# A change to a kernel

A Trainium2 kernel in raw Bass. Each change is traced through the code before it is run; then its result is given, and at the end why.

## The inputs

The reference program's inputs, by name, type and shape:

~~~text
L0_attn_x: float32 [1, 2048, 128]
L0_attn_wq: float32 [128, 128]
L0_attn_w_down: float32 [128, 64]
L0_attn_wk_up: float32 [64, 128]
L0_attn_wv_up: float32 [64, 128]
L0_attn_wo: float32 [128, 128]
L0_ffn_in_proj_w: float32 [384, 128]
L0_ffn_in_proj_b: float32 [384]
L0_ffn_out_proj_w: float32 [128, 128]
L0_ffn_out_proj_b: float32 [128]
L0_ffn_ln1_g: float32 [128]
L0_ffn_ln1_b: float32 [128]
L0_ffn_ln2_g: float32 [128]
L0_ffn_ln2_b: float32 [128]
L0_ffn_wg: float32 [128, 8]
L0_ffn_w1: float32 [8, 128, 512]
L0_ffn_b1: float32 [8, 512]
L0_ffn_w2: float32 [8, 512, 128]
L0_ffn_b2: float32 [8, 128]
~~~

## The kernel

This version passes the check below. Parts that the changes do not touch are left out, as marked.

~~~python
from contextlib import ExitStack
import numpy as np
import concourse.bass as bass
from concourse import mybir
from concourse.alu_op_type import AluOpType as ALU
ACT = mybir.ActivationFunctionType
AX = mybir.AxisListType.X
F32 = mybir.dt.float32
BF16 = mybir.dt.bfloat16
I32 = mybir.dt.int32
P = 128
D = 128
S = 2048
T = S // P
G = 4
GT = T // G
GW = GT * P
E = 8
FF = 512
FC = FF // P
CAP = S // E
H = 16
HD = D // H
NG = 4
GH = H // NG
PAGE = 32
PAGES = S // PAGE
EPS = 1e-5
SCALE = float(HD) ** -0.5
SAFE = 40.0
MASKED = -1e30
Q_PIECE = (2, 0, 0, 0, 1, 1)
K_PIECE = (0, 1, 0, 2, 0, 1)
HALF = P // 2
PAIRS = H // 2
SHIFT_ROW = len(Q_PIECE) * HD
MASK_ROW = SHIFT_ROW + 3
PER_TILE = P // PAGE
USED = MASK_ROW + GT * (PER_TILE - 1)
VW = HD + 1
VC = 32
assert USED <= HALF
def score_units(c):
    whole = [(0, 1), (2, 3)]
    units = []
    for j in range(GT * c):
        units.append([[[(h, j, GW * c, GW, 0)] for h in pair] for pair in whole])
    j, q = GT * c, GW * c
    units.append([[[(h, j, q, 4 * P, 0)] for h in pair] for pair in whole])
    units.append([[[(h, j + 1, q + P, 3 * P, 0), (h, j + 3, q + 3 * P, P, 3 * P)] for h in pair] for pair in whole])
    units.append([[[(h, j + 2, q + 2 * P, 2 * P, 0), (h + 2, j + 2, q + 2 * P, 2 * P, 2 * P)] for h in (0, 1)]])
    return units
BLOCKS = [(c, g) for c in range(G) for g in range(NG)]
GROUPS = [(k, group) for k, (c, _) in enumerate(BLOCKS) for group in score_units(c)]
UNITS = [(k, m, banks) for m, (k, group) in enumerate(GROUPS) for banks in group]
FIRST_UNIT = [min(n for n, unit in enumerate(UNITS) if unit[1] == m) for m in range(len(GROUPS))]
LAST_UNIT = [max(n for n, unit in enumerate(UNITS) if unit[1] == m) for m in range(len(GROUPS))]
LAST_GROUP = [max(m for m, group in enumerate(GROUPS) if group[0] == k) for k in range(len(BLOCKS))]
SLOTS = 3
PB = 8
OB = 2
LAG = 2
TE = GT * E
EARLY = G - 1
SLOT_AT = {1: (1, 3, 5), 2: (1, 3, 5, 9), 3: (1, 3, 6, 9, 12)}
SLOT_GROUPS = [min(m for m in range(len(GROUPS)) if GROUPS[m][0] == k) + at
               for k in range(NG, len(BLOCKS)) for at in SLOT_AT[BLOCKS[k][0]]]
EARLY_STEPS = [(step, i) for g in range(EARLY)
               for step, i in [(s, g) for s in "OAPCLRKB"] + [(s, t) for t in range(GT * g, GT * (g + 1)) for s in "HE"]]
assert len(SLOT_GROUPS) >= len(EARLY_STEPS)
EARLY_AT = list(zip(SLOT_GROUPS, EARLY_STEPS))
EARLY_BANK = {step: 7 - GROUPS[m][0] % OB for m, step in EARLY_AT}
EXP_AFTER = {LAST_UNIT[m] + SLOTS + 2: i for m, (step, i) in EARLY_AT if step == "L"}
ORDER = (
    {
        "pe": "A0 W0 A1 P0 P1 D0 C0 D1 D2 L0 A2 C1 P2 R0 A3 D3 P3 K0 D4 L1 D5 D6 D7 R1 H0 K1 C2 C3 B0 E0 E1 L2 "
              "E2 E3 B1 R2 E4 E5 K2 E6 E7 L3 B2 E8 E9 R3 E10 E11 K3 E12 E13 B3 E14 T0 E15 T1 T2 T3",
        "act": "A0 A1 M0 M1 C0 L0 A2 C1 A3 D0 K0 M2 L1 M3 D1 K1 C2 C3 B0 E0 E1 E2 L2 E3 B1 E4 E5 K2 V0 E6 E7 L3 "
               "B2 S0 E8 E9 E10 E11 K3 E12 V1 E13 B3 E14 T0 E15 V2 S1 T1 S2 T2 S3 T3",
        "dve": "X0 X1 W0 X2 P0 P1 X3 L0 R0 P2 K0 P3 L1 R1 D0 K1 H0 E0 E1 L2 E2 R2 E3 K2 Z0 E4 E5 F0 L3 E6 E7 R3 "
               "E8 E9 K3 Z1 E10 E11 E12 F1 E13 Z2 E14 E15 F2 Z3 F3",
        "pool": "X0 X1 X2 P0 P1 X3 D0 B0 B1 B2 B3 P2 P3 E0 E1 E2 E3 Z0 E4 E5 F0 E6 E7 E8 E9 Z1 E10 E11 E12 E13 Z2 "
                "F1 E14 E15 F2 Z3 F3",
    },
    {
        "pe": "O3 A3 P3 C3 L3 R3 K3 B3 E12 E13 E14 E15",
        "act": "A3 M3 C3 L3 K3 B3 E12 E13 E14 E15",
        "dve": "O3 X3 P3 L3 R3 K3 E12 E13 E14 E15 Z3 F3",
        "pool": "X3 P3 B3 E12 E13 E14 E15 Z3",
    },
)
def steps(n, engine):
    return [(word[0], int(word[1:])) for word in ORDER[n][engine].split()]
def build(nc, a, out):
    with ExitStack() as ctx:
        def sb(name, shape, dt=F32):
            return ctx.enter_context(nc.sbuf_tensor(name, shape, dt))
        def sem(name):
            return ctx.enter_context(nc.semaphore(name))
        ps = ctx.enter_context(nc.psum_tensor("ps", [P, 8, 512], F32))
        ident = sb("ident", [P, P])
        tri_bf = sb("tri_bf", [P, 2, P], BF16)
# ... lines 103 to 108 left out
        g1c = sb("g1c", [P, 2])
# ... lines 110 to 118 left out
        x_tm = sb("x_tm", [P, T, D])
        trio = sb("trio", [P, 3 * S])
        xT = trio[:, 0:S]
# ... lines 122 to 137 left out
        def rows(k):
            return arena[:, S * k:S * (k + 1)].rearrange("p (t d) -> p t d", d=D)
# ... lines 140 to 142 left out
        y1T = arena[:, 4 * S:5 * S], trio[:, S:2 * S]
# ... lines 144 to 183 left out
        piece_dram = nc.dram_tensor("piece_dram", [2, len(Q_PIECE), HD, 2, PAIRS, S], BF16).ap()
        shift_dram = nc.dram_tensor("shift_dram", [H, S], F32).ap()
        row_dram = nc.dram_tensor("row_dram", [H, S], BF16).ap()
        shift3_dram = nc.dram_tensor("shift3_dram", [3, H, S], BF16).ap()
# ... lines 188 to 194 left out
        ln_part, ln_stats, ln_var, ln_rstd, ln_offset, normed = ([sem(f"{n}_{kind}") for kind in ("rows", "ln1", "ln2", "attn")]
            for n in ("ln_part", "ln_stats", "ln_var", "ln_rstd", "ln_offset", "normed"))
        turned, copied = ([sem(f"{n}_{kind}") for kind in ("rows", "y1", "out", "attn")] for n in ("turned", "copied"))
        mha_mm, mha_read, logit_mm = sem("mha_mm"), sem("mha_read"), sem("logit_mm")
        max_ready, kept, high_mm, low_mm = (sem(n) for n in ("max_ready", "kept", "high_mm", "low_mm"))
        route, logit_sub, exp_ready, pick_ready, place_mm, coef_ready, coef_mm, coefT_ready = (sem(n) for n in
            ("route", "logit_sub", "exp_ready", "pick_ready", "place_mm", "coef_ready", "coef_mm", "coefT_ready"))
# ... lines 202 to 205 left out
        x_new = [sem(f"x_new_{after}") for after in ("ffn0", "attn", "ffn1")]
# ... lines 207 to 218 left out
        ROWS, LN1, LN2, ATTN = range(4)
        Y1, OUT = 1, 2
        CHAIN, BIAS, MISC = 4, 6, 7
        def cols(g):
            return slice(GW * g, GW * (g + 1))
        def bank_tiles(b):
            return ps[:, b, :].rearrange("p (t d) -> p t d", d=D)
        def rows_of(v, n=GT):
            return v.unsqueeze(1).to_broadcast([P, n, D])
        def group(g):
            return slice(GT * g, GT * (g + 1))
        def by_head(w):
            return w.rearrange("p (pair two d) -> p d two pair", two=2, d=HD)
        def by_half(w):
            return w.rearrange("p (d two pair) -> p d two pair", two=2, d=HD)
        def normed_groups(kind):
            return {ROWS: 0, LN2: G - 1}.get(kind, G)
        def base_rows(n, g):
            return base[n][:, GT * (g % 2):GT * (g % 2 + 1), :] if n else base[0][:, group(g), :]
        def base_tile(n, t):
            return base[n][:, t % (2 * GT) if n else t, :]
        SMALL, MHA, ROUTE, FOLD = 3, 6, 4, 2
        PACK_DMAS, SHIFT_DMAS = 4, 2
        STORE_DMAS = len(set(Q_PIECE))
        BOUNDS, BOUND_NORMS, BOUND_SHIFT = 7, 2, 5
        @block.sync
        def _(sp):
            def load_x(g):
                sp.dma_start(x_tm[:, group(g), :],
                             a["x"][cols(g), :].rearrange("(t p) d -> p t d", p=P)).then_inc(x_in[g], 16)
# ... lines 249 to 275 left out
            for side in range(2):
                for half in range(2):
                    src = a["template"][side].bitcast(BF16).unsqueeze(1).to_broadcast([USED - SHIFT_ROW, PAIRS, S])
                    sp.dma_start(packed[HALF * half + SHIFT_ROW:HALF * half + USED, side, :, :], src).then_inc(template_in, 16)
            def load_packed(from_pairs, pairs, where, done):
                for side in range(2):
                    for half in range(2):
                        src = piece_dram[side, :, :, half, from_pairs, where].rearrange("b d p n -> (b d) p n")
                        sp.dma_start(packed[HALF * half:HALF * half + SHIFT_ROW, side, pairs, where], src).then_inc(done, 16)
            def load_shift_row(g):
                sp.wait_ge(row_out, 16 * (g + 1))
                if g == 0:
                    sp.wait_ge(template_in, 16 * 2 * 2)
                for half in range(2):
                    at = HALF * half + SHIFT_ROW
                    sp.dma_start(packed[at:at + 1, 0, :, cols(g)],
                                 row_dram[PAIRS * half:PAIRS * (half + 1), cols(g)].unsqueeze(0)).then_inc(packed_in[g], 16)
            for g in range(G):
                for side, pieces in enumerate((Q_PIECE, K_PIECE)):
                    sp.wait_ge(low_piece, 2 * g + side + 1)
                    for k in range(3):
# ... lines 297 to 299 left out
                        src = piece[:, side, k, cols(g)].unsqueeze(1).to_broadcast([P, len(at), GW])
                        sp.dma_start(dst, src).then_inc(piece_out, 16)
                sp.wait_ge(piece_out, 16 * 2 * STORE_DMAS * (g + 1))
                load_packed(slice(0, PAIRS), slice(0, PAIRS), cols(g), packed_in[g])
                if g >= 1:
                    load_shift_row(g - 1)
                sp.wait_ge(bound, BOUNDS * g + BOUND_SHIFT)
                sp.dma_start(row_dram[:, cols(g)], shift_row[:, cols(g)]).then_inc(row_out, 16)
            load_shift_row(G - 1)
            sp.wait_ge(flag_ready, 1)
            beyond_safe = sp.value_load(flag[0:1, 0:1], min_val=0, max_val=H)
            with sp.If(beyond_safe > 0):
# ... lines 312 to 318 left out
                with sp.Fori(0, NG) as g:
# ... lines 320 to 322 left out
                    dst = shift_dram[bass.ds(g * GH, GH), :].rearrange("h (t p) -> (h t) p", p=P)
                    sp.dma_start(dst, topT[:, :]).then_inc(top_out, 16)
                sp.wait_ge(top_out, 16 + 16 * NG)
                for half in range(2):
# ... lines 327 to 339 left out
            for g in range(G):
                sp.wait_ge(x_new[2], g + 1)
                sp.dma_start(out[cols(g), :].rearrange("(t p) d -> p t d", p=P),
                             x_tm[:, GT * g:GT * (g + 1), :]).then_inc(stored, 16)
            sp.wait_ge(stored, 16 * G)
        @block.gpsimd
        def _(pool):
            def ln_rsqrt(kind, n, g):
                t, q, with_offset = group(g), G * n + g, g < normed_groups(kind)
                pool.wait_ge(ln_stats[kind], q + 1)
                pool.tensor_scalar(var_eps[:, t], mv[:, t, 1], EPS, None, ALU.add).then_inc(ln_var[kind], 1)
                if with_offset:
                    pool.tensor_scalar(neg_mean[:, t], mv[:, t, 0], -1.0, None, ALU.mult).then_inc(ln_offset[kind], 1)
                pool.wait_ge(ln_var[kind], q + 1)
                pool.tensor_tensor(rstd[:, t], var_eps[:, t], neg_half[:], ALU.pow).then_inc(ln_rstd[kind], 1)
                if with_offset:
                    pool.wait_ge(ln_rstd[kind], q + 1)
                    pool.wait_ge(ln_offset[kind], 2 * (normed_groups(kind) * n + g) + 1)
                    pool.tensor_tensor(offset[:, t], neg_mean[:, t], rstd[:, t], ALU.mult).then_inc(ln_offset[kind], 1)
            def add_bias(n, g):
                pool.wait_ge(x_new[1] if n else x_in[g], g + 1 if n else 16)
                pool.tensor_tensor(xb[n][:, group(g), :], x_tm[:, group(g), :], rows_of(lnb[:, 1, :]),
                                   ALU.add).then_inc(xb_ready, 1)
            def add_experts(n, t):
                k = T * n + t
# ... lines 365 to 368 left out
                pool.tensor_tensor(q, pair[n][:, t % 2, 0:2 * D], pair[n][:, t % 2, 2 * D:4 * D],
                                   ALU.add).then_inc(quad_ready, 1)
                pool.wait_ge(quad_ready, 2 * k + 1)
                pool.tensor_tensor(q[:, 0:D], q[:, 0:D], q[:, D:2 * D], ALU.add).then_inc(quad_ready, 1)
                pool.wait_ge(quad_ready, 2 * k + 2)
                if t % GT == 0:
                    pool.wait_ge(bias_read, G * n + t // GT + 1)
                pool.tensor_tensor(y[:, t, :], q[:, 0:D], base_tile(n, t), ALU.add).then_inc(z_ready, 1)
            def normalise(kind, n, g):
                pool.wait_ge(ln_offset[kind], 2 * (normed_groups(kind) * n + g) + 2)
                for t in range(GT * g, GT * (g + 1)):
                    ins = pool.tensor_scalar(y[:, t, :], y[:, t, :], rstd[:, t:t + 1], offset[:, t:t + 1], ALU.mult, ALU.add)
                ins.then_inc(normed[kind], 1)
            pool.memset(neg_half[:], -0.5).then_inc(prep_pool, 1)
            pool.wait_ge(prep_pool, 1)
            def feed_forward(n):
                for step, g in steps(n, "pool"):
                    if step == "X":
                        ln_rsqrt(ROWS, n, g)
                    elif step == "P":
                        ln_rsqrt(LN1, n, g)
                    elif step == "Z":
                        ln_rsqrt(LN2, n, g)
                    elif step == "F" and n == 0:
                        ln_rsqrt(ATTN, n, g)
                    elif step == "D":
                        pool.wait_ge(const_in, 16 * SMALL)
                        pool.tensor_scalar(lnb[:], lnb[:], 0.5, None, ALU.mult).then_inc(prep_pool, 1)
                        pool.wait_ge(prep_pool, 2)
                    elif step == "B":
                        add_bias(n, g)
                    elif step == "E":
                        add_experts(n, g)
            feed_forward(0)
            pool.memset(v_st[:, :, :, HD:VW], 1.0).then_inc(v_ones, 1)
            pool.wait_ge(piece_out, 16 * 2 * STORE_DMAS * G)
            for g in range(EARLY):
                ln_rsqrt(ROWS, 1, g)
                add_bias(1, g)
                ln_rsqrt(LN1, 1, g)
                normalise(LN1, 1, g)
                for t in range(GT * g, GT * (g + 1)):
                    add_experts(1, t)
                ln_rsqrt(LN2, 1, g)
                normalise(LN2, 1, g)
                pool.wait_ge(normed[LN2], EARLY + g + 1)
                pool.tensor_tensor(y[:, group(g), :], y[:, group(g), :], rows_of(lnb[:, 0, :]), ALU.mult).then_inc(z_part, 1)
                pool.wait_ge(z_part, G + g + 1)
                pool.wait_ge(xb_ready, G + g + 1)
                pool.tensor_tensor(x_tm[:, group(g), :], y[:, group(g), :], xb[1][:, group(g), :], ALU.add).then_inc(x_new[2], 1)
            feed_forward(1)
        @block.scalar
        def _(act):
            def normalise(kind, n, g, src, dst):
                act.wait_ge(ln_offset[kind], 2 * (normed_groups(kind) * n + g) + 2)
                for t in range(GT * g, GT * (g + 1)):
                    ins = nc.scalar.activation(dst[:, t, :], src[:, t, :], ACT.Identity,
                                               bias=offset[:, t:t + 1], scale=rstd[:, t:t + 1])
                ins.then_inc(normed[kind], 1)
            def copy_turned(kind, n, g, bank, dst):
                act.wait_ge(turned[kind], G * n + g + 1)
                nc.scalar.activation(dst[:, cols(g)], ps[:, bank, :], ACT.Copy).then_inc(copied[kind], 1)
            def gate_exp(n, g):
                act.wait_ge(logit_sub, G * n + g + 1)
                nc.scalar.activation(expo[n][:, group(g), :], logit[n][:, group(g), :], ACT.Exp).then_inc(exp_ready, 1)
            def feed_forward(n):
                for step, g in steps(n, "act"):
                    q, bank = G * n + g, CHAIN + g % 2
                    if step == "A":
                        copy_turned(ROWS, n, g, bank, xT)
                    elif step == "M":
                        normalise(LN1, n, g, y, y)
                    elif step == "C":
                        act.wait_ge(route_in, 16 * ROUTE)
                        act.wait_ge(turned[Y1], q + 1)
                        nc.scalar.activation(y1T[n][:, cols(g)], ps[:, bank, :], ACT.Identity,
                                             bias=g1c[:, 1:2], scale=g1c[:, 0:1]).then_inc(copied[Y1], 1)
                    elif step == "L":
                        gate_exp(n, g)
                    elif step == "D":
                        act.wait_ge(prep_mm, 4 + g)
                        nc.scalar.activation(w12[:, 512 * g:512 * (g + 1)], ps[:, g, :], ACT.Copy).then_inc(prep_act, 1)
                    elif step == "K":
                        act.wait_ge(coef_mm, q + 1)
                        nc.scalar.activation(coefT[:, g, :], ps[0:TE, MISC, P * (2 + g % 2):P * (3 + g % 2)],
                                             ACT.Copy).then_inc(coefT_ready, 1)
                    elif step == "B":
                        act.wait_ge(bias_mm, q + 1)
                        nc.scalar.activation(base_rows(n, g), bank_tiles(BIAS), ACT.Copy).then_inc(bias_read, 1)
                    elif step == "E":
                        t, k = g, T * n + g
                        act.wait_ge(high_mm, k + 1)
                        act.wait_ge(coef_ready, G * n + t // GT + 1)
                        if t >= 2:
                            act.wait_ge(pair_ready, k - 1)
                        for e in range(E // 2, E):
                            cut = slice(D * (e - E // 2), D * (e - E // 2 + 1))
                            ins = nc.scalar.activation(prod[n][:, t % 2, cut], ps[:, t % 2, cut], ACT.Copy,
                                                       scale=coef[n][:, t, e:e + 1])
                        ins.then_inc(high_ready, 1)
                    elif step == "V":
                        normalise(LN2, n, g, y, y)
                    elif step == "S":
                        normalise(ATTN, n, g, x_tm, xn)
                    elif step == "T":
                        copy_turned(ATTN, n, g, bank, xT)
            feed_forward(0)
            def take_values(g):
                act.wait_ge(v_mm, g + 1)
                nc.scalar.activation(v_st[:, group(g), :, 0:HD],
                                     ps[:, 4 * (g % 2) + 1, :].rearrange("p (t h d) -> p t h d", h=H, d=HD),
                                     ACT.Copy).then_inc(v_ready, 1)
            for w in range(2 * G + 1):
                if w < 2 * G:
                    act.wait_ge(rotated, w + 1)
                    nc.scalar.activation(piece[:, w % 2, 0, cols(w // 2)], rope[:, w % 2, 2, :],
                                         ACT.Copy).then_inc(high_piece, 1)
                    nc.scalar.activation(square[:, w, :], rope[:, w % 2, 2, :], ACT.Square).then_inc(squared, 1)
                if w >= 1:
                    act.wait_ge(rest_ready, w)
                    nc.scalar.activation(piece[:, (w - 1) % 2, 1, cols((w - 1) // 2)], rope[:, (w - 1) % 2, 3, :],
                                         ACT.Copy).then_inc(mid_piece, 1)
                if w >= 2 and w % 2 == 0:
                    take_values(w // 2 - 1)
            for n in range(len(UNITS)):
                act.wait_ge(score_mm, n + 1)
                if n >= PB:
                    act.wait_ge(pv_done, UNITS[n - PB][1] + 1)
                at = 2 * (n % SLOTS)
                nc.scalar.activation(pexp[:, n % PB, :], ps[:, at:at + 2, :].rearrange("p b n -> p (b n)"), ACT.Exp,
# ... lines 499 to 503 left out
        def _(dve):
            def ln_stats_of(kind, n, g, src):
                for t in range(GT * g, GT * (g + 1)):
                    ins = dve.bn_stats(stats[:, t, :], src[:, t, :])
                ins.then_inc(ln_part[kind], 1)
                dve.wait_ge(ln_part[kind], G * n + g + 1)
                for t in range(GT * g, GT * (g + 1)):
                    ins = dve.bn_aggr(mv[:, t, :], stats[:, t, :])
                ins.then_inc(ln_stats[kind], 1)
            def by_expert(bank, bank_cols, g):
                return ps[:, bank, bank_cols + TE * g:bank_cols + TE * (g + 1)].rearrange("p (t e) -> p t e", e=E)
            def over_experts(v, g):
                return v[:, group(g)].unsqueeze(2).to_broadcast([P, GT, E])
            def add_attention(g, bank):
                dve.wait_ge(out_mm, g + 1)
                dve.tensor_tensor(x_tm[:, group(g), :], x_tm[:, group(g), :], bank_tiles(bank), ALU.add).then_inc(x_new[1], 1)
            def row_stats(n, g):
                dve.wait_ge(x_new[1] if n else x_in[g], g + 1 if n else 16)
                ln_stats_of(ROWS, n, g, x_tm)
            def add_mha(n, g, bank):
                q = G * n + g
                dve.wait_ge(mha_mm, q + 1)
                dve.wait_ge(ln_rstd[ROWS], q + 1)
                if n == 0:
                    dve.wait_ge(prep_dve, 3)
                for t in range(GT * g, GT * (g + 1)):
                    ins = dve.scalar_tensor_tensor(y[:, t, :], ps[:, bank, D * (t % GT):D * (t % GT + 1)],
                                                   rstd[:, t:t + 1], b_mha[:], ALU.mult, ALU.add)
                ins.then_inc(mha_read, 1)
                dve.wait_ge(mha_read, q + 1)
                ln_stats_of(LN1, n, g, y)
            def sub_max(n, g, bank):
                q, tt = G * n + g, group(g)
                dve.wait_ge(logit_mm, q + 1)
                dve.tensor_reduce(row_max[:, tt], by_expert(bank, 0, g), AX, ALU.max).then_inc(max_ready, 1)
                dve.wait_ge(max_ready, q + 1)
                dve.tensor_tensor(logit[n][:, tt, :], by_expert(bank, 0, g), over_experts(row_max, g),
                                  ALU.subtract).then_inc(logit_sub, 1)
            def pick_expert(n, g):
                q, tt = G * n + g, group(g)
                if n == 0:
                    dve.wait_ge(route_in, 16 * ROUTE)
                dve.wait_ge(exp_ready, q + 1)
                dve.tensor_reduce(row_sum[:, tt], expo[n][:, tt, :], AX, ALU.add).then_inc(route, 1)
                dve.scalar_tensor_tensor(ranked[n][:, tt, :], expo[n][:, tt, :], 1.0, rank[:, tt, :],
                                         ALU.is_ge, ALU.mult).then_inc(route, 1)
                dve.wait_ge(route, 4 * q + 2)
                dve.tensor_reduce(row_pick[:, tt], ranked[n][:, tt, :], AX, ALU.max).then_inc(route, 1)
                dve.reciprocal(gate[:, tt], row_sum[:, tt]).then_inc(route, 1)
                dve.wait_ge(route, 4 * q + 4)
                dve.tensor_tensor(pick_bf[:, TE * g:TE * (g + 1)].rearrange("p (t e) -> p t e", e=E), ranked[n][:, tt, :],
                                  over_experts(row_pick, g), ALU.is_equal).then_inc(pick_ready, 1)
                dve.tensor_tensor(pick[:, tt, :], ranked[n][:, tt, :], over_experts(row_pick, g),
                                  ALU.is_equal).then_inc(pick_ready, 1)
            def keep_expert(n, g, bank):
                q, tt = G * n + g, group(g)
                dve.wait_ge(place_mm, q + 1)
                dve.wait_ge(pick_ready, 2 * q + 2)
                dve.scalar_tensor_tensor(pick[:, tt, :], by_expert(bank, P, g), float(CAP), pick[:, tt, :],
                                         ALU.is_le, ALU.mult).then_inc(kept, 1)
                dve.wait_ge(kept, q + 1)
                dve.tensor_tensor(coef[n][:, tt, :], pick[:, tt, :], over_experts(gate, g), ALU.mult).then_inc(coef_ready, 1)
                dve.wait_ge(coef_ready, q + 1)
            def low_experts(n, t, bank):
                k = T * n + t
                dve.wait_ge(low_mm, k + 1)
                dve.wait_ge(high_ready, k + 1)
                if t >= 2:
                    dve.wait_ge(quad_ready, 2 * (k - 2) + 1)
                for e in range(E // 2):
                    ins = dve.scalar_tensor_tensor(pair[n][:, t % 2, D * e:D * (e + 1)], ps[:, bank, D * e:D * (e + 1)],
                                                   coef[n][:, t, e:e + 1], prod[n][:, t % 2, D * e:D * (e + 1)],
                                                   ALU.mult, ALU.add)
                ins.then_inc(pair_ready, 1)
            def out_stats(n, g):
                dve.wait_ge(z_ready, T * n + GT * (g + 1))
                ln_stats_of(LN2, n, g, y)
            def feed_forward(n):
                for step, g in steps(n, "dve"):
# ... lines 583 to 603 left out
                    elif step == "D":
                        dve.wait_ge(fold_in, 16 * FOLD)
                        dve.wait_ge(prep_mm, 6)
                        dve.tensor_tensor(b12_cols, ps[:, 2, 0:E].unsqueeze(1).to_broadcast([P, GT, E]),
                                          b2_t.unsqueeze(1).to_broadcast([P, GT, E]), ALU.add).then_inc(prep_dve, 1)
                    elif step == "H":
                        dve.wait_ge(prep_mm, 7)
                        dve.wait_ge(const_in, 16 * SMALL)
                        dve.tensor_tensor(b12_big[:], ps[0:TE, 2, P:2 * P].unsqueeze(1).to_broadcast([TE, GT, D]),
                                          tile_is[:].unsqueeze(2).to_broadcast([TE, GT, D]), ALU.mult).then_inc(prep_dve, 1)
                        dve.wait_ge(prep_mm, 8)
                        dve.tensor_copy(by_half(wkv[:, 0, :]), by_head(ps[:, 3, 0:D]))
# ... lines 616 to 620 left out
                    elif step == "F":
                        if g < G - 1:
                            dve.wait_ge(normed[LN2], g + 1)
                            dve.tensor_tensor(y[:, tt, :], y[:, tt, :], rows_of(lnb[:, 0, :]), ALU.mult).then_inc(z_part, 1)
                            dve.wait_ge(z_part, q + 1)
                            dve.wait_ge(xb_ready, q + 1)
                            dve.tensor_tensor(x_tm[:, tt, :], y[:, tt, :], xb[n][:, tt, :], ALU.add).then_inc(x_new[0], 1)
                        else:
                            dve.wait_ge(ln_stats[LN2], q + 1)
# ... lines 630 to 636 left out
                            for t in range(GT * g, GT * (g + 1)):
                                ins = dve.scalar_tensor_tensor(x_tm[:, t, :], y[:, t, :], rstd[:, t:t + 1], xb[n][:, t, :],
                                                               ALU.mult, ALU.add)
                            ins.then_inc(x_new[2 * n], 1)
                        if n == 0:
                            dve.wait_ge(x_new[0], g + 1)
                            ln_stats_of(ATTN, n, g, x_tm)
            feed_forward(0)
# ... lines 645 to 647 left out
            for k, w in enumerate((wq[:], wkv[:, 0, :])):
                even_odd = w.rearrange("p (n two head) -> p n two head", two=2, head=H)
                to = wsw[:, k, :].rearrange("p (n two head) -> p n two head", two=2, head=H)
                dve.tensor_scalar(to[:, :, 0, :], even_odd[:, :, 1, :], -1.0, None, ALU.mult).then_inc(prep_dve, 1)
                dve.tensor_copy(to[:, :, 1, :], even_odd[:, :, 0, :]).then_inc(prep_dve, 1)
            dve.wait_ge(rope_in, 16 * 2)
            dve.memset(bound_k[:, 0:1], 0.0)
            dve.memset(worst[:, 0:1], 0.0)
            def bound_rows(g):
# ... lines 657 to 663 left out
                dve.wait_ge(bound, at + 3)
                dve.tensor_scalar(line[:, g:g + 1], bound_k[:, g + 1:g + 2], -0.51, None, ALU.mult).then_inc(bound, 1)
                dve.wait_ge(bound, at + 4)
                dve.tensor_scalar(shift_row[:, cols(g)], norms[0], -0.51, line[:, g:g + 1], ALU.mult, ALU.add).then_inc(bound, 1)
                dve.tensor_tensor(bound_qk[:, g:g + 1], longest[:, 0, g:g + 1], bound_k[:, g + 1:g + 2], ALU.add).then_inc(bound, 1)
                dve.wait_ge(bound, at + 6)
                dve.tensor_tensor(worst[:, g + 1:g + 2], worst[:, g:g + 1], bound_qk[:, g:g + 1], ALU.max).then_inc(bound, 1)
            for w in range(2 * G + 2):
                if w < 2 * G:
                    g, side = w // 2, w % 2
                    dve.wait_ge(proj_mm, w + 1)
                    for k, table in enumerate((cos, sin)):
                        dve.tensor_tensor(rope[:, w % 2, k, :], ps[:, 4 * (g % 2) + 2 * side + k, :],
                                          table[:, cols(g)], ALU.mult).then_inc(rope_part, 1)
                    dve.wait_ge(rope_part, 2 * w + 2)
                    if w >= 2:
                        dve.wait_ge(rest_ready, w - 1)
                        dve.wait_ge(squared, w - 1)
                    dve.tensor_tensor(rope[:, w % 2, 2, :], rope[:, w % 2, 0, :], rope[:, w % 2, 1, :],
                                      ALU.add).then_inc(rotated, 1)
                if 1 <= w <= 2 * G:
                    v = w - 1
# ... lines 686 to 690 left out
                if w >= 2:
                    v = w - 2
                    dve.wait_ge(mid_piece, v + 1)
                    dve.tensor_tensor(piece[:, v % 2, 2, cols(v // 2)], rope[:, v % 2, 3, :],
                                      piece[:, v % 2, 1, cols(v // 2)], ALU.subtract).then_inc(low_piece, 1)
                if w >= 3 and w % 2 == 1:
                    bound_rows((w - 3) // 2)
            dve.wait_ge(bound, BOUNDS * G)
            dve.tensor_scalar(beyond[:, 0:1], worst[:, G:G + 1], 2 * SAFE / SCALE, None, ALU.is_le).then_inc(bound, 1)
            dve.wait_ge(bound, BOUNDS * G + 1)
            dve.tensor_scalar(beyond[:, 1:2], beyond[:, 0:1], -1.0, 1.0, ALU.mult, ALU.add).then_inc(bound, 1)
            dve.wait_ge(beyond_mm, 1)
            dve.tensor_scalar(flag[:], ps[0:1, 0, 0:1], -2.0, None, ALU.mult).then_inc(flag_ready, 1)
            dve.wait_ge(flag_ready, 1)
            beyond_safe = dve.value_load(flag[0:1, 0:1], min_val=0, max_val=H)
            with dve.If(beyond_safe > 0):
                dve.memset(top[:, GH * T:P], 0.0).then_inc(max_read, 2)
                dve.sem_inc(top_ready, 1)
                with dve.Fori(0, NG) as gg:
                    for m in range(GH * T):
                        t = m % T
                        dve.wait_ge(max_mm, gg * (GH * T) + m + 1)
                        flat = ps[:, 4 * (m % 2):4 * (m % 2) + 4, :].rearrange("p b n -> p (b n)")
                        dve.tensor_reduce(top[:, m:m + 1], flat[:, 0:P * (t + 1)], AX, ALU.max).then_inc(max_read, 1)
                    dve.wait_ge(top_mm, gg + 2)
                    dve.wait_ge(top_out, gg * 16 + 16)
                    dve.tensor_scalar(topT[:], ps[0:GH * T, 0, 0:P], -1.0, None, ALU.mult).then_inc(top_ready, 1)
                dve.wait_ge(shift_in, 16 * 2)
                dve.tensor_copy(shift3[:, 0, :], shift).then_inc(true_shift, 1)
                dve.wait_ge(true_shift, 1)
                dve.tensor_tensor(shift_rest, shift, shift3[:, 0, :], ALU.subtract).then_inc(true_shift, 1)
                dve.wait_ge(true_shift, 2)
                dve.tensor_copy(shift3[:, 1, :], shift_rest).then_inc(true_shift, 1)
                dve.wait_ge(true_shift, 3)
                dve.tensor_tensor(shift3[:, 2, :], shift_rest, shift3[:, 1, :], ALU.subtract).then_inc(true_shift, 1)
                dve.wait_ge(true_shift, 4)
            dve.memset(ps[:, 6:8, :], 0.0).then_inc(o_clear, 1)
            def take_output(k):
                c, g = BLOCKS[k]
                dve.wait_ge(pv_done, LAST_GROUP[k] + 1)
                if k:
                    dve.wait_ge(o_read, k)
                dve.transpose(o_t[:].rearrange("p t v -> p (t v)"), ps[:, 6 + k % OB, :]).then_inc(o_turned, 1)
                dve.wait_ge(o_turned, k + 1)
                dve.reciprocal(den[:], o_t[:, :, HD]).then_inc(den_ready, 1)
                dve.wait_ge(den_ready, k + 1)
                if g == 0 and c:
                    dve.wait_ge(copied[OUT], c)
                dve.tensor_tensor(attn_n[:, :, HD * g:HD * (g + 1)], o_t[:, :, 0:HD],
                                  den[:].unsqueeze(2).to_broadcast([P, GW // VC, HD]), ALU.mult).then_inc(o_read, 1)
                if g == NG - 1:
                    dve.wait_ge(o_read, k + 1)
                    dve.transpose(oT[:, cols(c)], attn_n[:].rearrange("p t v -> p (t v)")).then_inc(copied[OUT], 1)
            def early(step, i):
                bank, q, k = EARLY_BANK[step, i], G + i, T + i
                if step == "O":
                    add_attention(i, bank)
                    row_stats(1, i)
                elif step == "A":
                    dve.wait_ge(turned[ROWS], q + 1)
                    dve.tensor_copy(xT[:, cols(i)], ps[:, bank, :]).then_inc(copied[ROWS], 1)
                elif step == "P":
                    add_mha(1, i, bank)
                elif step == "C":
                    dve.wait_ge(turned[Y1], q + 1)
                    dve.tensor_scalar(y1T[1][:, cols(i)], ps[:, bank, :], g1c[:, 0:1], g1c[:, 1:2],
                                      ALU.mult, ALU.add).then_inc(copied[Y1], 1)
                elif step == "L":
                    sub_max(1, i, bank)
                elif step == "R":
                    keep_expert(1, i, bank)
                elif step == "K":
                    dve.wait_ge(coef_mm, q + 1)
                    dve.tensor_copy(coefT[:, i, :], ps[0:TE, bank, P * (2 + i % 2):P * (3 + i % 2)]).then_inc(coefT_ready, 1)
                elif step == "B":
                    dve.wait_ge(bias_mm, q + 1)
                    dve.tensor_copy(base_rows(1, i), bank_tiles(bank)).then_inc(bias_read, 1)
                elif step == "H":
                    dve.wait_ge(high_mm, k + 1)
                    if i >= 2:
                        dve.wait_ge(pair_ready, k - 1)
                    for e in range(E // 2, E):
                        cut = slice(D * (e - E // 2), D * (e - E // 2 + 1))
                        ins = dve.tensor_scalar(prod[1][:, i % 2, cut], ps[:, bank, cut], coef[1][:, i, e:e + 1], None, ALU.mult)
                    ins.then_inc(high_ready, 1)
                elif step == "E":
                    low_experts(1, i, bank)
            dve.wait_ge(piece_out, 16 * 2 * STORE_DMAS * G)
            for m in range(len(GROUPS)):
                if m in LAST_GROUP:
                    take_output(LAST_GROUP.index(m))
                for at, (step, i) in EARLY_AT:
                    if at == m:
                        if step == "R":
                            pick_expert(1, i)
                        if step == "O" and i:
                            out_stats(1, i - 1)
                        early(step, i)
            out_stats(1, EARLY - 1)
            feed_forward(1)
        @block.tensor
        def _(pe):
            def by_tile(bank, g, lhs, rhs, done):
                for k in range(GT):
                    n = P * (GT * g + k)
                    ins = pe.matmul(ps[:, bank, D * k:D * (k + 1)], lhs[:, n:n + P], rhs, start=True, stop=True)
                ins.then_inc(done, 1)
            misc_read = {"L": logit_sub, "R": kept, "K": coefT_ready}
            misc_steps = [(step, G * n + g) for n in range(2) for step, g in steps(n, "pe") if step in misc_read]
            def misc_free(step, q):
                at = misc_steps.index((step, q))
                if at:
                    last, of = misc_steps[at - 1]
                    pe.wait_ge(misc_read[last], of + 1)
            def turn_rows(kind, g, src, bank):
                for k in range(GT):
                    ins = pe.transpose(ps[:, bank, P * k:P * (k + 1)], src[:, GT * g + k, :], ident[:])
                ins.then_inc(turned[kind], 1)
            def project_out(g, bank):
                pe.wait_ge(copied[OUT], g + 1)
                if g == 0:
                    pe.wait_ge(wo_in, 16 * GH)
                by_tile(bank, g, oT, wqo[:, 1, :], out_mm)
            def mha(n, g, bank):
                if n == 0:
                    pe.wait_ge(prep_dve, 4)
                pe.wait_ge(copied[ROWS], G * n + g + 1)
                by_tile(bank, g, xT, w_mha[:], mha_mm)
            def logits(n, g, bank):
                pe.wait_ge(copied[Y1], G * n + g + 1)
                if n == 0:
                    pe.wait_ge(route_in, 16 * ROUTE)
                for t in range(GT * g, GT * (g + 1)):
                    ins = pe.matmul(ps[:, bank, E * t:E * (t + 1)], y1T[n][:, P * t:P * (t + 1)], wg[:],
                                    start=True, stop=True)
                ins.then_inc(logit_mm, 1)
            def places(n, g, bank):
                pe.wait_ge(pick_ready, 2 * (G * n + g) + 1)
                first, end = GT * g, GT * (g + 1)
                pe.matmul(ps[:, bank, P + E * first:P + E * end], tri_bf[:, 0, :], pick_bf[:, E * first:E * end],
                          start=True, stop=False)
                for back in range(1, end):
                    at = max(first, back)
                    ins = pe.matmul(ps[:, bank, P + E * at:P + E * end], tri_bf[:, 1, :],
                                    pick_bf[:, E * (at - back):E * (end - back)], start=False, stop=(back == end - 1))
                ins.then_inc(place_mm, 1)
            def turn_coef(n, g, bank):
                pe.wait_ge(coef_ready, G * n + g + 1)
                pe.transpose(ps[0:TE, bank, P * (2 + g % 2):P * (3 + g % 2)],
                             coef[n][:, group(g), :].rearrange("p t e -> p (t e)"), ident[:]).then_inc(coef_mm, 1)
            def bias(n, g, bank):
                pe.wait_ge(coefT_ready, G * n + g + 1)
                pe.matmul(ps[:, bank, :], coefT[:, g, :], b12_big[:].rearrange("p t d -> p (t d)"), start=True, stop=False)
                for k in range(GT):
                    n0 = P * (GT * g + k)
                    ins = pe.matmul(ps[:, bank, D * k:D * (k + 1)], y1T[n][:, n0:n0 + P], ident[:],
                                    start=False, stop=(k == GT - 1))
                ins.then_inc(bias_mm, 1)
            def experts(n, t, high, bank):
                pe.matmul(ps[:, bank, :], y1T[n][:, P * t:P * (t + 1)], w12[:, 512 * high:512 * (high + 1)],
                          start=True, stop=True).then_inc(high_mm if high else low_mm, 1)
            def feed_forward(n):
                for step, g in steps(n, "pe"):
# ... lines 854 to 865 left out
                    elif step == "A":
                        if n == 0 and g >= 2:
                            pe.wait_ge(copied[Y1], g - 1)
                        pe.wait_ge(x_new[1] if n else x_in[g], g + 1 if n else 16)
                        if n == 0:
                            pe.wait_ge(mha_in, 16 * MHA)
# ... lines 872 to 874 left out
                    elif step == "C":
                        pe.wait_ge(normed[LN1], q + 1)
                        turn_rows(Y1, g, y, bank)
                    elif step == "L":
# ... lines 879 to 922 left out
                    elif step == "T":
                        if g >= 2:
                            pe.wait_ge(copied[ATTN], g - 1)
                        pe.wait_ge(normed[ATTN], g + 1)
                        turn_rows(ATTN, g, xn, bank)
            feed_forward(0)
            pe.wait_ge(prep_dve, PREP_DVE + 5)
            def project(g):
                pe.wait_ge(copied[ATTN], g + 1 if g == 0 else G)
                if g >= 2:
                    pe.wait_ge(bound, BOUNDS * (g - 2) + BOUND_SHIFT)
                    pe.wait_ge(v_ready, g - 1)
                    pe.wait_ge(rope_part, 4 * (g - 2) + 4)
                for side in range(2):
                    for k, lhs in enumerate(((wq[:], wsw[:, 0, :]), (wkv[:, 0, :], wsw[:, 1, :]))[side]):
                        ins = pe.matmul(ps[:, 4 * (g % 2) + 2 * side + k, :], lhs, xT[:, cols(g)], start=True, stop=True)
                    ins.then_inc(proj_mm, 1)
            def norms_and_values(g):
                for side in range(2):
                    pe.wait_ge(squared, 2 * g + side + 1)
                    pe.wait_ge(rope_part, 4 * g + 2 * side + 2)
                    pe.matmul(ps[0:H, 4 * (g % 2) + 2 * side, :], head_of[:], square[:, 2 * g + side, :],
                              start=True, stop=True).then_inc(norm_mm, 1)
                by_tile(4 * (g % 2) + 1, g, xT, wkv[:, 1, :], v_mm)
# ... lines 947 to 982 left out
                c, g = BLOCKS[k]
                if n == 0 or UNITS[n - 1][0] != k and g == 0:
                    pe.wait_ge(packed_in[c], 16 * (PACK_DMAS + SHIFT_DMAS))
                if n >= SLOTS:
                    pe.wait_ge(exp_done, n - SLOTS + 1)
                for i in range(len(banks[0])):
                    for b in range(2):
                        h, j, q, w, col = banks[b][i]
                        rows = slice(HALF * b, HALF * b + (USED if j >= GT * c else MASK_ROW))
                        pair = (GH * g + h) // 2
                        ins = pe.matmul(ps[:, 2 * (n % SLOTS) + b, col:col + w], packed[rows, 1, pair, P * j:P * (j + 1)],
                                        packed[rows, 0, pair, q:q + w], start=True, stop=True,
                                        tile_position=(HALF * b, 0))
                ins.then_inc(score_mm, 1)
            def values(m):
                k, group_units = GROUPS[m]
                c, g = BLOCKS[k]
                first = m == 0 or GROUPS[m - 1][0] != k
                pe.wait_ge(exp_done, LAST_UNIT[m] + 1)
                if first and k >= OB:
                    pe.wait_ge(o_turned, k - OB + 1)
                if first and k - 1 in LAST_EARLY:
                    early_read(*LAST_EARLY[k - 1])
                pieces = [(FIRST_UNIT[m] + u, b, block) for u, banks in enumerate(group_units)
                          for b in range(2) for block in banks[b]]
                for n, b, (h, j, q, w, col) in sorted(pieces, key=lambda x: (x[2][1], x[2][0])):
                    ins = pe.matmul(ps[32 * h:32 * h + VW, 6 + k % OB, q - GW * c:q - GW * c + w],
                                    v_st[:, j, GH * g + h, :], pexp[:, n % PB, 512 * b + col:512 * b + col + w],
                                    start=(j == 0), stop=(j == GT * c + 2), tile_position=(0, 32 * h), skip_group_check=True)
                ins.then_inc(pv_done, 1)
            LAST_EARLY = {GROUPS[m][0]: step for m, step in EARLY_AT}
            def early_read(step, i):
                done, count = {
                    "O": (x_new[1], i + 1), "A": (copied[ROWS], G + i + 1), "P": (mha_read, G + i + 1),
                    "C": (copied[Y1], G + i + 1), "L": (logit_sub, G + i + 1), "R": (kept, G + i + 1),
                    "K": (coefT_ready, G + i + 1), "B": (bias_read, G + i + 1), "H": (high_ready, T + i + 1),
                    "E": (pair_ready, T + i + 1)}[step]
                pe.wait_ge(done, count)
            def early(at, step, i):
                bank, k = EARLY_BANK[step, i], GROUPS[EARLY_AT[at][0]][0]
                if at and GROUPS[EARLY_AT[at - 1][0]][0] == k:
                    early_read(*EARLY_AT[at - 1][1])
                else:
                    pe.wait_ge(o_turned, k)
                if step == "O":
                    project_out(i, bank)
                elif step == "A":
                    pe.wait_ge(x_new[1], i + 1)
                    turn_rows(ROWS, i, x_tm, bank)
                elif step == "P":
                    mha(1, i, bank)
                elif step == "C":
                    pe.wait_ge(normed[LN1], G + i + 1)
                    turn_rows(Y1, i, y, bank)
                elif step == "L":
                    logits(1, i, bank)
                elif step == "R":
                    places(1, i, bank)
                elif step == "K":
                    turn_coef(1, i, bank)
                elif step == "B":
                    bias(1, i, bank)
                else:
                    experts(1, i, int(step == "H"), bank)
            pe.wait_ge(o_clear, 1)
            pe.wait_ge(v_ones, 1)
            done = 0
            for m in range(len(GROUPS)):
                while done < min(LAST_UNIT[m] + SLOTS, len(UNITS)):
                    scores(done)
                    done += 1
                values(m)
                for at, (where, (step, i)) in enumerate(EARLY_AT):
                    if where == m:
                        early(at, step, i)
            early_read(*EARLY_AT[-1][1])
            feed_forward(1)
PREP_MM, PREP_DVE = 8, 7
def bf16_bits(x):
    return (x.astype(np.float32).view(np.uint32) >> 16).astype(np.uint16)
def constants():
    inv = 1.0 / 10000.0 ** (np.arange(0, HD, 2, dtype=np.float32) / HD)
    ang = np.outer(np.arange(S, dtype=np.float32), inv)
    rope = np.stack([np.cos(ang), np.sin(ang)]).astype(np.float32)
    rope = np.repeat(rope.transpose(0, 2, 1), 2 * H, axis=1)
    te = np.arange(P)
    tile, page = np.arange(S) // P % GT, np.arange(S) % P // PAGE
# ... lines 1070 to 1077 left out
    return {
# ... lines 1079 to 1082 left out
        "rank": np.tile(E - np.arange(E, dtype=np.float32), T),
# ... lines 1084 to 1087 left out
def kernel(**inputs):
# ... lines 1089 to 1105 left out
    a = {k: nc.dram_tensor(f"in_{k}", x.shape, mybir.dt.from_np(x.dtype), kind="ExternalInput").ap()
         for k, x in arrays.items()}
    out = nc.dram_tensor("out_rows", (S, D), F32, kind="ExternalOutput").ap()
# ... lines 1109 to 1112 left out
~~~

## The check

Each version is built for the chip and then run in the instruction-level simulator with its race detector on. The run must end, and the outputs must be finite and agree with the reference within bounds. A version can fail by a data race, a semaphore race, a deadlock, NaN or inf, wrong values, a read of memory that it has not written, or a refusal by the build. The simulator fills memory that was never written with NaN and refuses most reads of bytes that still belong to an earlier tile.

## Change 1, to the kernel above

~~~diff
--- before.py
+++ after.py
@@ -62,11 +62,11 @@
 LAG = 2
 TE = GT * E
 EARLY = G - 1
-SLOT_AT = {1: (1, 3, 5), 2: (1, 3, 5, 9), 3: (1, 3, 6, 9, 12)}
+SLOT_AT = {1: (1, 4), 2: (1, 3, 5, 9), 3: (1, 4, 7, 9, 12)}
 SLOT_GROUPS = [min(m for m in range(len(GROUPS)) if GROUPS[m][0] == k) + at
                for k in range(NG, len(BLOCKS)) for at in SLOT_AT[BLOCKS[k][0]]]
 EARLY_STEPS = [(step, i) for g in range(EARLY)
-               for step, i in [(s, g) for s in "OAPCLRKB"] + [(s, t) for t in range(GT * g, GT * (g + 1)) for s in "HE"]]
+               for step, i in [(s, g) for s in "OPLRKB"] + [(s, t) for t in range(GT * g, GT * (g + 1)) for s in "HE"]]
 assert len(SLOT_GROUPS) >= len(EARLY_STEPS)
 EARLY_AT = list(zip(SLOT_GROUPS, EARLY_STEPS))
 EARLY_BANK = {step: 7 - GROUPS[m][0] % OB for m, step in EARLY_AT}
@@ -741,20 +741,20 @@
                 if g == NG - 1:
                     dve.wait_ge(o_read, k + 1)
                     dve.transpose(oT[:, cols(c)], attn_n[:].rearrange("p t v -> p (t v)")).then_inc(copied[OUT], 1)
+            def turn_rows(kind, g, src, dst):
+                for down in range(P // VC):
+                    for across in range(P // VC):
+                        to = dst[VC * across:VC * (across + 1), cols(g)].rearrange("p (t b r) -> p t b r", b=P // VC, r=VC)
+                        ins = dve.transpose(to[:, :, down, :], src[VC * down:VC * (down + 1), group(g), VC * across:VC * (across + 1)])
+                ins.then_inc(copied[kind] if kind == ROWS else turned[kind], 1)
             def early(step, i):
                 bank, q, k = EARLY_BANK[step, i], G + i, T + i
                 if step == "O":
                     add_attention(i, bank)
                     row_stats(1, i)
-                elif step == "A":
-                    dve.wait_ge(turned[ROWS], q + 1)
-                    dve.tensor_copy(xT[:, cols(i)], ps[:, bank, :]).then_inc(copied[ROWS], 1)
+                    turn_rows(ROWS, i, x_tm, xT)
                 elif step == "P":
                     add_mha(1, i, bank)
-                elif step == "C":
-                    dve.wait_ge(turned[Y1], q + 1)
-                    dve.tensor_scalar(y1T[1][:, cols(i)], ps[:, bank, :], g1c[:, 0:1], g1c[:, 1:2],
-                                      ALU.mult, ALU.add).then_inc(copied[Y1], 1)
                 elif step == "L":
                     sub_max(1, i, bank)
                 elif step == "R":
@@ -785,6 +785,12 @@
                             pick_expert(1, i)
                         if step == "O" and i:
                             out_stats(1, i - 1)
+                        if step == "L":
+                            dve.wait_ge(normed[LN1], G + i + 1)
+                            turn_rows(Y1, i, y, y1T[1])
+                            dve.wait_ge(turned[Y1], G + i + 1)
+                            dve.tensor_scalar(y1T[1][:, cols(i)], y1T[1][:, cols(i)], g1c[:, 0:1], g1c[:, 1:2],
+                                              ALU.mult, ALU.add).then_inc(copied[Y1], 1)
                         early(step, i)
             out_stats(1, EARLY - 1)
             feed_forward(1)
@@ -1013,8 +1019,8 @@
             LAST_EARLY = {GROUPS[m][0]: step for m, step in EARLY_AT}
             def early_read(step, i):
                 done, count = {
-                    "O": (x_new[1], i + 1), "A": (copied[ROWS], G + i + 1), "P": (mha_read, G + i + 1),
-                    "C": (copied[Y1], G + i + 1), "L": (logit_sub, G + i + 1), "R": (kept, G + i + 1),
+                    "O": (x_new[1], i + 1), "P": (mha_read, G + i + 1),
+                    "L": (logit_sub, G + i + 1), "R": (kept, G + i + 1),
                     "K": (coefT_ready, G + i + 1), "B": (bias_read, G + i + 1), "H": (high_ready, T + i + 1),
                     "E": (pair_ready, T + i + 1)}[step]
                 pe.wait_ge(done, count)
@@ -1026,14 +1032,8 @@
                     pe.wait_ge(o_turned, k)
                 if step == "O":
                     project_out(i, bank)
-                elif step == "A":
-                    pe.wait_ge(x_new[1], i + 1)
-                    turn_rows(ROWS, i, x_tm, bank)
                 elif step == "P":
                     mha(1, i, bank)
-                elif step == "C":
-                    pe.wait_ge(normed[LN1], G + i + 1)
-                    turn_rows(Y1, i, y, bank)
                 elif step == "L":
                     logits(1, i, bank)
                 elif step == "R":
~~~

### Trace

1. The hunks, in the diff's order.
- `SLOT_AT` and `EARLY_STEPS`: slots become (1, 4), (1, 3, 5, 9), (1, 4, 7, 9, 12). Steps A and C leave the early list, so `EARLY_AT`, `EARLY_BANK` and `EXP_AFTER` shift.
- A new `turn_rows` on the Vector engine: 16 transposes of 32-partition pieces, SBUF to SBUF. It increments `copied[ROWS]` or `turned[Y1]`.
- Vector `early`: O now also fills `xT[:, cols(i)]` from `x_tm`. Branches A and C go.
- Vector group loop: before L it waits for `normed[LN1]`, turns `y` into `y1T[1]`, waits for `turned[Y1]`, then scales in place and increments `copied[Y1]`.
- PE `early_read`: entries A and C go.
- PE `early`: branches A and C go, and with them the calls `turn_rows(ROWS, i, x_tm, bank)` and `turn_rows(Y1, i, y, bank)`.

2. Slot count. Blocks 4 to 7 give 4·2 = 8, blocks 8 to 11 give 16, blocks 12 to 15 give 20, so 44 in all. Steps: 3·(6 + 8) = 42. The assert 44 >= 42 holds. `score_units` gives 7, 11 and 15 groups for c = 1, 2, 3, so the largest offsets 4, 9 and 12 stay inside their blocks.

3. Placement by index. For g=0: O is at (block 4, group 1), P (4,4), L (5,1), R (5,4). For g=1: O (9,5), P (9,9), L (10,1), R (10,3). For g=2: O (12,12), P (13,1), L (13,4), R (13,7). The last step, E11, is index 41 at (15,7). `project_out` needs `copied[OUT]` at 1, 2, 3, which come from `take_output` of blocks 3, 7 and 11. Each precedes its O.

4. Does R starve the gate's exponential? `EXP_AFTER` puts it at `LAST_UNIT[m] + 5`. Before `values(m2)` PE has issued scores through unit `LAST_UNIT[m2] + 2`, so L to R must span 3 units. The tightest gap is (10,1) to (10,3), two groups of two units each, which is 4. That closes. The lines in which ACT calls it are left out.

5. PSUM banks. O in block 4 uses bank 7 - 0 = 7, while block 4's values use bank 6. PE waits `o_turned` >= 4, so block 3's bank 7 has been read. P follows in the same block after `early_read("O", 0)`, which waits `x_new[1]`. L in block 5 uses bank 6 and waits `o_turned` >= 5. Then `values` of block 6 waits on the last early step of block 5. The protocol covers the shorter list.

6. The index arithmetic of `turn_rows`. `to[:, :, down, :]` is [32, 4, 32] and the source is [32, 4, 32]. Block t takes source row 32·down + r, column 32·across + d, to partition 32·across + d, column 128·t + 32·down + r. That is the full transpose, tile by tile; first trip (0,0), middle (2,1) and last (3,3) agree. The Trainium skill's page "VectorE: DVE Perf Modes" says the Vector transpose works only in 32×32 blocks landing in SBUF, and this loop respects that. Every piece starts on a quadrant, with one input. Whether the builder takes a three-dimensional pattern here is not settled by the printed lines: existing transposes pass flattened operands, which leaves some risk.

7. Ordering of O's transposes. `add_attention` increments `x_new[1]`, and `row_stats` waits for `g + 1` on it before the transposes read `x_tm`. Older PE reads of `xT` (projection and values) come before `project_out` on PE, and `dve.wait_ge(out_mm, g + 1)` orders the overwrite after them. `mha` then waits `copied[ROWS]` >= 4 + i + 1: ACT gave 4 in the first pass and the Vector engine gives 5, 6, 7. That matches.

8. Ordering before L. The removed PE wait on `normed[LN1]` is replaced by the Vector wait on `G + i + 1`, and Pool's `normalise(LN1, 1, g)` supplies 5, 6, 7 after ACT's four. Pool depends on LN1 statistics from P, earlier in Vector order, so no cycle forms. The transposes increment `turned[Y1]` to 5, 6, 7, and the in-place scale waits for the same value. `logits` waits `copied[Y1]`. Pool's later overwrite of `y` depends on expert products that follow this read.

9. What did the removed PE calls increment, and who still counts on it? PE's `turn_rows` ends with `ins.then_inc(turned[kind], 1)`. Before the change, `turned[ROWS]` got 4 from A0 to A3 of pass 0, 3 from early A, and 1 from A3 of pass 1: 8. The new Vector routine has `copied[kind] if kind == ROWS else turned[kind]`, so for ROWS it never touches `turned[ROWS]`.

10. The remaining consumer is ACT in `feed_forward(1)`. `ORDER[1]["act"]` begins with A3, which calls `copy_turned(ROWS, 1, 3, bank, xT)`. Its first line is `act.wait_ge(turned[kind], G * n + g + 1)`, which is 4·1 + 3 + 1 = 8. Increments now available: 4 from pass 0, 0 early, 1 from pass 1's A3, total 5. The call of `turn_rows` in PE's A branch lies in left-out lines, but the passing count of 8 fits exactly one increment per A step, and the diff changes none there. The wait for 8 is never met.

11. Does anything else free it? `turned` has separate entries for rows, y1, out and attn, so `turned[Y1]` and `turned[ATTN]` cannot fill it. `turned[Y1]` itself ends right: 4 + 3 + 1 = 8 for ACT's C3. ACT stuck at A3 never gives `copied[ROWS]` = 8. PE's P3 then waits for 8 in `mha`, the Vector engine's P3 waits on `mha_mm`, and `x_new[2]` never reaches 4. SP's final loop waits `x_new[2]` >= 4 and stops too.

12. Could something fail earlier? The early steps 5 to 8 show no race, no unwritten read and no wrong value. `copied[ROWS]` increments from ACT and the Vector engine stay apart in time. The only prior candidate is a build refusal of the transpose's operand shape, which is possible but unsupported by any printed rule. The hang does not depend on schedule: 5 is short of 8 on every run. The forecast is that the kernel runs through the early steps and then stalls at ACT's A3 of the second feed-forward pass.

Verdict before the run: it deadlocks (chance of passing: 4 in 100).

### Result

The version deadlocked.

~~~text
DeadlockException: Deadlock detected!
simulate(): machine quiescent with 37 timeline(s) still parked — deadlock:
  core 0 I-1831: parked on SemWait { wait: SyncWait { sync_type: semaphore, id: 152, ant_name: Some("turned_rows"), wait_mode: sem_ge_imm, wait_value: Some(8), wait_reg: None }, receive_overhead_ns: 8 }
  core 0 I-261: parked on SemWait { wait: SyncWait { sync_type: semaphore, id: 185, ant_name: Some("x_new_ffn1"), wait_mode: sem_ge_imm, wait_value: Some(4), wait_reg: None }, receive_overhead_ns: 0 }
  core 0 I-3331: parked on SemWait { wait: SyncWait { sync_type: semaphore, id: 160, ant_name: Some("mha_mm"), wait_mode: sem_ge_imm, wait_value: Some(8), wait_reg: None }, receive_overhead_ns: 11 }
  core 0 I-6178: parked on SemWait { wait: SyncWait { sync_type: semaphore, id: 156, ant_name: Some("copied_rows"), wait_mode: sem_ge_imm, wait_value: Some(8), wait_reg: None }, receive_overhead_ns: 29 }
[cut]
~~~

## Trying a fix

Steps 9 to 11 found it: `turned_rows` parks at wait value 8 with only 5 supplied; `x_new_ffn1` 4, `mha_mm` 8 and `copied_rows` 8 follow. `copy_turned` must count one PE turn, not four, in pass 1; extra increments would only stand for turns PE never makes.

~~~diff
--- before.py
+++ after.py
@@ -427,5 +427,5 @@
                 ins.then_inc(normed[kind], 1)
             def copy_turned(kind, n, g, bank, dst):
-                act.wait_ge(turned[kind], G * n + g + 1)
+                act.wait_ge(turned[kind], (G - EARLY) * n + g + 1)
                 nc.scalar.activation(dst[:, cols(g)], ps[:, bank, :], ACT.Copy).then_inc(copied[kind], 1)
             def gate_exp(n, g):
~~~

With `EARLY` 3, the wait in pass 1 becomes (4 - 3) + 3 + 1 = 5, exactly PE's A3 increment. Pass 0 keeps 1 to 4 for rows and attention. `copied[ROWS]` and `turned[Y1]` still end at 8, so P3 and C3 proceed. The remaining risk is a hidden fault: wrong values from the piecewise transposes, which the deadlock kept from comparison, or a late race in the last group. Both look unlikely from the printed lines. Chance of passing: 86 in 100.

The patched version passed the check.

The passing run confirms that a wait for 5 lets ACT's A3 go on, and the check found no second fault; the patched version was not run on a chip. The patch cures the fault: A3 still waits for PE's own turn, whose increment the try took from a left-out line. Nothing of the change is given up. ATTN is unaffected, since its calls have `n` = 0. No other printed wait needs mending.

## Why change 1 failed

A cumulative wait can be met only if enough increments remain in the program; that rule follows from the code, and the message confirms it. Before the change, PE's three early A steps made the count in `copy_turned` exact. A chip would stall too, by the same count; the Trainium skill's page "Debugging Trainium Hangs" lists unsatisfiable semaphore waits as a cause of hangs (not run).

The trace in hindsight. The forecast of a deadlock was right. Steps 9 and 10 decided it, and step 11 named the followers in advance. Step 10 rested partly on the left-out PE branch for A, inferred from the old total of 8; the message and the patched version's wait for 5 bear it out. Step 4 left ACT's use of `EXP_AFTER` unseen. Step 6 left open whether the builder takes the three-dimensional transpose patterns; the failing version was built and simulated, and the patched version keeps them and gives right values in the simulator. That does not prove them on a chip.

To carry over. When a change takes increments away from a semaphore, as when a step moves to another engine, recount every remaining cumulative wait on that semaphore, including waits in a later pass that the diff does not touch.
